# A change to a kernel

A Trainium2 kernel in raw Bass. Each change is traced through the code before it is run; then its result is given, and at the end why.

## The inputs

The reference program's inputs, by name, type and shape:

~~~text
x: float32 [8, 64, 224, 224]
L0_conv_W_id: float32 [64, 64, 3, 3]
L0_conv_b_id: float32 [64]
L0_conv_W_dl: float32 [64, 64]
L0_conv_b_dl: float32 [64]
L0_conv_W_al: float32 [64, 64]
L0_conv_b_al: float32 [64]
L0_conv_W1_low: float32 [4, 64]
L0_conv_W2_low: float32 [64, 4]
L0_conv_W_dh: float32 [192, 192]
L0_conv_b_dh: float32 [192]
L0_conv_W_ah: float32 [192, 192]
L0_conv_b_ah: float32 [192]
L0_conv_W1_high: float32 [12, 192]
L0_conv_W2_high: float32 [192, 12]
L0_conv_W_enc: float32 [64, 256, 3, 3]
L0_conv_b_enc: float32 [64]
~~~

## The kernel

This version passes the check below. Parts that the changes do not touch are left out, as marked.

~~~python
from collections import namedtuple
from contextlib import ExitStack
import numpy as np
import concourse.bass as bass
from concourse import mybir
ALU = mybir.AluOpType
ACT = mybir.ActivationFunctionType
AX = mybir.AxisListType
F32 = mybir.dt.float32
F16 = mybir.dt.float16
B, C, H, W = 8, 64, 224, 224
HW = H * W
G = 32
P = 128
HALF = H // 2
EPS = 1e-5
TAPS = 9
WP = W + 2
R = 8
# ... lines 20 to 26 stand in the diff
NSET = 6
VR = 2 * R
LB = B - 1
CR = 8
NCH = HALF // CR
PER = CR // 2
ER = 8
NE = H // ER
EH = ER + 2
CH = 4
NTILE = W // 4
# ... lines 38 to 42 left out
EN = ER * W // 2
D_EVEN_AT = 6952
# ... lines 45 to 50 left out
SX = CR * W
ROWS = HR * P
DEC_LO = [-0.07576571478927333, -0.02963552764599851, 0.49761866763201545, 0.8037387518059161,
          0.29785779560527736, -0.09921954357684722, -0.012603967262037833, 0.0322231006040427]
DEC_HI = [-0.0322231006040427, -0.012603967262037833, 0.09921954357684722, 0.29785779560527736,
# ... lines 56 to 58 left out
NK = len(MX)
NF = 7
SUM_L = float(np.sum(DEC_LO) ** 3)
SUM_H = float(np.sum(DEC_LO) ** 2 * np.sum(DEC_HI))
NG = 2 * NF
NS1 = 2 * H + NG
# ... lines 65 to 71 stand in the diff
    system = np.array([at[m] * g[:, k] for m in range(4) for k in range(3)])
    wanted = np.array([[float(j == m + k) for j in range(NI)] for m in range(4) for k in range(3)])
    b = np.linalg.lstsq(system, wanted, rcond=None)[0]
    b[np.abs(b) < 1e-12] = 0.0
    b[5] /= STEP ** 3
    return b
def constants():
# ... lines 79 to 85 left out
    low, high = circulant(DEC_LO, 4) @ level2, circulant(DEC_HI, 4) @ level2
# ... lines 87 to 90 left out
    moved = np.concatenate([low.T @ basis.T, high.T @ basis.T], axis=1)
    fh = np.concatenate([low.T[:, :HR], moved[:, :NF], high.T[:, :HR], moved[:, NF:], low.T[:, HR:], high.T[:, HR:]], axis=1)
    fw = np.zeros((H, 2, NI, NTILE))
    bt = input_transform()
    for t in range(NTILE):
        for j in range(NI):
            if 0 <= 4 * t - 1 + j < W:
                fw[:, 0, :, t] += low[4 * t - 1 + j][:, None] * bt[:, j]
                fw[:, 1, :, t] += high[4 * t - 1 + j][:, None] * bt[:, j]
# ... lines 100 to 136 left out
def conv_preact(nc, t, out):
    x = t["x"]
    scratch = nc.dram_tensor("row_filtered", (2, HALF, H, P), F32, kind="Internal").ap()
    with ExitStack() as top:
        def sb(stack, name, shape, dt=F32):
            return stack.enter_context(nc.sbuf_tensor(name, shape, dt))
        def sem(stack, name):
            return stack.enter_context(nc.semaphore(name))
        ps = top.enter_context(nc.psum_tensor("ps", [P, 8, 512], F32))
        psum = [ps[:, i, :] for i in range(8)]
        partner = sb(top, "partner", [P, 3, P])
        mv_all = sb(top, "mv_all", [P, LB, 2])
        norm_all = sb(top, "norm_all", [P, B, 2])
        w_max = sb(top, "w_max", [P, 1])
        b_id = sb(top, "b_id", [P, 1])
        big = sb(top, "big", [P, 2 * ROWS])
        early, e_map = big[:, 0:2 * SX], big[:, 2 * SX:2 * ROWS]
        rows = [big[0:HALF, k * ROWS:k * ROWS + ROWS].rearrange("w (r s c) -> w r s c", r=HR, s=2) for k in range(2)]
        pool_of = sb(top, "pool_of", [P, C * W])
        e_max = sb(top, "e_max", [P, 4])
        einv = sb(top, "einv", [P, 1])
        emx = sb(top, "emx", [P, 7])
        unit = sb(top, "unit", [P, 1])
        shift = sb(top, "shift", [P, 4])
        rows_out = [sem(top, f"rows_out{k}") for k in range(2)]
        step_in = [sem(top, f"step_in{k}") for k in range(2)]
        with ExitStack() as mid:
            images, ahead = main(nc, x, t, out, ps, psum, sb, sem, top, pool_of, early, e_map, partner, mv_all, norm_all, w_max, unit)
            shared = [sb(mid, f"shared{k}", [P, NI * 3 * C]) for k in range(2)]
# ... lines 166 to 173 left out
            assert late + 4 * C <= ROWS
            xg = [pool_of[0:HALF, GS * g:GS * g + GS].rearrange("h (a c w) -> h a c w", a=2, c=CG) for g in range(NGR)]
            at = [0]
            def carve(lanes, n, dt, pattern, **sizes):
                v = pool_of[0:lanes, at[0]:at[0] + n]
                at[0] += n
                return (v if dt is F32 else v.bitcast(dt)).rearrange(pattern, **sizes)
            s_in = [carve(HALF, 2 * CH * P, F32, "w (h r e) -> w h r e", h=2, r=CH) for k in range(2)]
            scale_row = carve(P, C, F32, "p c -> p c")
            bias_row = carve(P, 2 * C, F32, "p (s c) -> p s c", s=2)
            halo_hl = carve(HALF, 2 * P, F16, "w (h k e) -> w h k e", h=2, k=2)
            assert at[0] <= 2 * GS
            fw = carve(HALF, 2 * 2 * VW, F16, "w (h b n) -> w h b n", h=2, b=2)
            assert at[0] <= 3 * GS
            s_hl = [carve(HALF, 2 * CH * P, F16, "w (h r k e) -> w h r k e", h=2, r=CH, k=2) for k in range(2)]
            in_second = at[0] - 2 * CH * P
            halo = pool_of[0:HALF, in_second:in_second + 2 * P].rearrange("w (h r e) -> w h r e", h=2, r=1)
            assert in_second + 2 * P <= 3 * GS <= at[0]
            inside = carve(P, 3 * NTILE, F16, "p (a b n) -> p a b n", a=3, b=2)
            spot = at[0]
            assert spot == D_EVEN_AT - 4 * MN and 3 * GS <= spot <= 4 * GS - 7 * C
            ab = carve(P, 4 * MN, F32, "p (k a n) -> p k a n", k=2, a=2)
            d_even = carve(P, 2 * EH * VW, F16, "p (b r s n) -> p b r s n", b=2, r=EH, s=2)
            bw = carve(P, 2 * C, F16, "p (i e) -> p i e", i=4)
            records7 = carve(P, NREC * 6, F32, "p (n k) -> p n k", k=6)
            assert at[0] <= SMALL_AT
# ... lines 200 to 208 left out
            sx = [early[:, SX // 2 * i:SX // 2 * i + SX // 2] for i in range(4)]
# ... lines 210 to 214 left out
            with ExitStack() as pre:
                u_sum = sb(pre, "u_sum", [HALF, 2, NG, C])
                mv = sb(pre, "mv", [HALF, C, 2])
# ... lines 218 to 222 left out
                c3 = {n: placed[n] if n in placed else sb(pre, n, list(t[n].shape)) for n in names}
                first = before_maps(nc, x, t, scratch, psum, sb, sem, rows, rows_out, step_in, xg, pool_of, spot, u_sum, mv, names, c3, partner, fw, halo, s_in,
                                    s_hl, halo_hl, shared, spare, w_max, b_id, scale_row, bias_row, norm_all, u32, b32, even,
                                    inside, e_max, einv, top, d_even, bw, link)
            maps = encoder(nc, x, t, scratch, rows[1], rows_out, step_in, ps, psum, sb, sem, top, weff, u32, b32, bn, b16, shift, inside, e_max, einv, b_id, early,
                           e_map, mv_all, fw, s_in, s_hl, halo_hl, d_even, ab, bw, records7, scale_row, bias_row, ahead, link)
# ... lines 229 to 260 left out
def shifted_rows(engine, v, bias_row):
    bias = bias_row[0:HALF, :, :].rearrange("w s c -> w (s c)").unsqueeze(1)
# ... lines 263 to 266 left out
def before_maps(nc, x, t, scratch, psum, sb, sem, rows, rows_out, step_in, xg, pool_of, spot, u_sum, mv, names, c3, partner, fw, halo, s_in,
# ... lines 268 to 270 left out
    with ExitStack() as s1:
# ... lines 272 to 277 left out
        root = sb(s1, "root", [P, 1])
# ... lines 279 to 288 left out
        diag = shared[1][0:C, 0:2 * C].rearrange("p (k c) -> p k c", k=2)
# ... lines 290 to 362 left out
        after = {"mean": 3, "variance": 9, "project": 15, "weigh": 23, "squeeze": 29, "excite": 33, "bias": 39,
                 "weights0": 45, "weights1": 49, "weights2": 53, "weights3": 57}
        stage_at = {n: s for s, n in after.items()}
        small, low_bank = psum[7], psum[6]
        def sync(sp):
            def load(k):
                wc, g = k // NGR, k % NGR
                for a, b, signal in ((0, 2, pair_in), (2, CG, group_in[0])) if k == 0 else ((0, CG, group_in[g]),):
                    for hc in range(2):
                        src = x[0, g * CG + a:g * CG + b, hc * HALF:hc * HALF + HALF, wc * HALF:wc * HALF + HALF]
                        sp.dma_start(xg[g][:, hc, a:b, :], src.rearrange("c h w -> h c w")).then_inc(signal, 16)
# ... lines 374 to 387 left out
            for s in range(2):
                sp.dma_start(w32[C * s:C * s + C, :, :], t["w_id"]).then_inc(w_in, 16)
# ... lines 390 to 423 left out
            for lane in (0, 32):
                sp.dma_start(b32[lane:lane + 6, :], brow.rearrange("a k y i e -> a (k y) (i e)")).then_inc(b32_in, 16)
# ... lines 426 to 431 left out
        def tensor(pe):
# ... lines 433 to 477 left out
            def bias():
# ... lines 479 to 545 left out
        def scalar(act):
            def excite():
# ... lines 548 to 551 left out
                act.activation(was_low, c3["wa_low"][:, :], ACT.Identity, scale=sg[0:C, 0:1]).then_inc(was_ready, 1)
                act.activation(bs[0:C, 0:1], c3["ba"][0:C, 0:1], ACT.Identity, scale=sg[0:C, 0:1]).then_inc(was_ready, 1)
# ... lines 554 to 558 left out
            def bias():
                act.wait_ge(sum_ready, 6)
                act.wait_ge(brow_zero, 1)
                for j, v in enumerate((-7 / 9, 14 / 9, 2 / 9, 28 / 27)):
                    act.activation(brow[:, 0, :, j, :], s_taps, ACT.Copy, scale=v).then_inc(brow_ready, 1)
                act.wait_ge(e_done, 1)
                for j, kx, v in ((0, 0, -1.0), (3, 2, -64 / 27)):
                    for n in range(2):
                        g = psum[6 + n][0:1, 0:CUT[n + 1] - CUT[n]].rearrange("p (y x e) -> p y x e", x=3, e=C)
                        act.activation(brow[:, 1, 2 * n:2 + n, j, :], g[:, :, kx, :], ACT.Copy, scale=v).then_inc(ends_ready, 1)
# ... lines 569 to 600 left out
        def vector(dve):
# ... lines 602 to 606 left out
            def spread(pairs):
# ... lines 608 to 622 left out
            def mean():
# ... lines 624 to 629 left out
                dve.tensor_tensor(dev[:, 0, :], dev[:, 0, :], mv[:, :, 1], ALU.add).then_inc(dev_ready, 1)
                step(dve.tensor_tensor_reduce(masked[:, 0, :], gm, c3["ident"][:, :], -1.0, 0.0, ALU.mult, ALU.add,
                                              neg_m[:, 0:1]))
            def variance():
# ... lines 634 to 636 left out
                dve.tensor_tensor_reduce(masked[:, 1, :], gvar.rearrange("p g a -> p (g a)"), c3["ident"][:, :],
                                         1.0, 0.0, ALU.mult, ALU.add, lane_var[:, 0:1]).then_inc(var_ready, 1)
            def second_project():
# ... lines 640 to 648 left out
                scale, shift = norm_all[:, 0, 0:1], norm_all[:, 0, 1:2]
# ... lines 650 to 665 left out
            def weigh():
# ... lines 667 to 672 left out
                dve.tensor_tensor(y[:, :], yd[:, :], yb[:, :], ALU.add).then_inc(y_ready, 1)
# ... lines 674 to 683 left out
            def bias():
# ... lines 685 to 771 left out
        def gpsimd(pool):
# ... lines 773 to 776 left out
            pool.tensor_tensor(root[:, :], lane_var[:, :], mhalf[:, :], ALU.pow).then_inc(root_ready, 1)
# ... lines 778 to 795 left out
def encoder(nc, x, t, scratch, rows_last, rows_out, step_in, ps, psum, sb, sem, top, weff, u32, b32, bn, b16, shift, inside, e_max, einv, b_id, early, e_map,
            mv_all,
            fw, s_in, s_hl, halo_hl, d_even, ab, bw, records, scale_row, bias_row, ahead, link):
    cleared, einv_ready, b32_in, act_rows, dve_rows, first_split, emx, _, _, spread_max, sx, stat_in, unit = link
    with ExitStack() as s4:
        d = [d_even, sb(s4, "d_odd", [P, 2, EH, 2, VW], F16)]
# ... lines 802 to 819 left out
        conv_done = sem(top, "conv_done")
# ... lines 821 to 827 left out
        map_done = sem(top, "map_done")
# ... lines 829 to 848 left out
        def part_of(n):
            v = e_map[:, n * EN:(n + 1) * EN] if n < NE else early[:, (n - NE) * EN:(n - NE + 1) * EN]
# ... lines 851 to 856 left out
        def sync(sp):
            def load(u):
                if u == HALF // CH - 1:
                    sp.wait_ge(rows_out[1], 80)
                sp.wait_ge(s_split, u - 3)
                for wc in range(2):
                    sp.dma_start(s_in[u % 2][:, wc, 0:rows_of(u), :].rearrange("w r e -> w (r e)"),
                                 scratch[wc, :, CH * u + 1:CH * u + 1 + rows_of(u), :].rearrange("w r e -> w (r e)"))\
                      .then_inc(step_in[u % 2], 16)
# ... lines 866 to 879 left out
            for u in (4, 5):
                load(u)
# ... lines 882 to 884 left out
            for step in range(NE):
                for i in range(CPS):
                    if i in (1, CPS - 1) and 2 * step + 6 + i // 2 // 3 < NU:
                        load(2 * step + 6 + i // 2 // 3)
# ... lines 889 to 891 left out
                    write(step + 1)
            sp.wait_ge(gen_done, tile_of(NE - 2, ER - 1))
            sp.wait_ge(aggregated, LB)
            ahead.weights_load(sp)
            for k in range(2):
# ... lines 897 to 902 stand in the diff
                if tile in (0, 1, 1 + CH):
                    pe.wait_ge(first_split, 1 + (tile + CH - 1) // CH)
                if tile == 1:
                    pe.wait_ge(act_rows, 5 * C // 2)
                    pe.wait_ge(dve_rows, 3 * C // 2)
# ... lines 908 to 938 left out
            def conv(step, bank, pair):
                n = step % 2
                for place, i in enumerate(pair):
# ... lines 942 to 944 left out
                    for k, (a, b, sw, ky) in enumerate(pieces):
                        if step == 0 and place == 0 and k == 0:
                            pe.wait_ge(cleared, 3)
                            pe.wait_ge(weights_high, PAIRS.index(pair) + 1)
                        if step == 0 and place == 0 and k == 12:
                            pe.wait_ge(weights_low, PAIRS.index(pair) + 1)
# ... lines 951 to 964 left out
            for step in range(NE):
# ... lines 966 to 976 left out
                if step == NE - 1:
                    pe.wait_ge(pads_set, 1)
                    ahead.clear(pe, d[1][:, 0, 2, :, :].rearrange("p s w -> p (s w)"), range(4))
                    ahead.spread_rows(pe)
# ... lines 981 to 983 left out
                if step == NE - 2:
                    pe.wait_ge(aggregated, LB)
                    ahead.partners(pe)
# ... lines 987 to 989 left out
                conv(step, 6, (3, 4)).then_inc(conv_done, 1)
                if step:
                    pe.wait_ge(z_done, step)
                conv(step, 4, (0, 5)).then_inc(conv_done, 1)
            ahead.conv_first(pe)
            pe.wait_ge(ab_done, NE)
            pe.wait_ge(z_done, NE)
            ahead.conv_rest(pe)
        def scalar(act):
# ... lines 999 to 1007 left out
            def put(step):
# ... lines 1009 to 1012 left out
                for k in range(4):
                    ins = act.activation(o[:, k, :], z_of(step)[:, k, :], ACT.Identity, scale=e_max[:, k:k + 1], bias=b_id[:, 0:1])
                ins.then_inc(map_done, 1)
            def scale(step):
# ... lines 1017 to 1024 left out
                for k in (3, 1, 2):
                    ins = act.activation(side[:, k, :], ab[:, k % 2, 1, :], ACT.Identity, scale=2.0 ** k, bias=shift[:, k:k + 1])
                ins.then_inc(scaled, 1)
            def positive(step):
                act.wait_ge(z_done, step + 1)
                act.activation(side_of(step), z_of(step), ACT.Relu, scale=99.0).then_inc(pos_done, 1)
            def copy_second(step):
                act.wait_ge(conv_done, 2 * step + 1)
# ... lines 1033 to 1036 left out
                act.activation(ab[:, 1, :, :], ps[:, 5:7, MN:2 * MN], ACT.Identity, bias=shift[:, 0:1]).then_inc(second_copied, 1)
            def high_weights(g):
                act.activation(of_nodes(weff[0], g), of_nodes(u32, g), ACT.Identity, scale=einv[:, 0:1]).then_inc(weights_high, 1)
            def full_weights(g):
                act.activation(of_nodes(u32, g), of_nodes(u32, g), ACT.Identity, scale=einv[:, 0:1]).then_inc(weights_full, 1)
            def bias():
                act.wait_ge(cleared, 3)
                act.activation(bw[0:6, :, :].rearrange("p i e -> p (i e)"), b32[0:6, :], ACT.Identity, scale=einv[0:6, 0:1])
                act.activation(b16[32:38, :], b32[32:38, :], ACT.Identity, scale=einv[32:38, 0:1])
                act.activation(bn[0:38, :], b32[0:38, :], ACT.Identity, scale=einv[0:38, 0:1]).then_inc(bias_high, 1)
            def inner_bias():
                act.wait_ge(bias_summed, 1)
                for k, v in enumerate((1 / 2, 17 / 6, -13 / 18, 371 / 54)):
                    act.activation(shift[:, k:k + 1], psum[7][:, P:P + 1], ACT.Copy, scale=v * 9 / 14).then_inc(shift_set, 1)
            def between(tile):
                if tile == 2:
                    act.wait_ge(einv_ready, 1)
                if tile == 10:
                    bias()
                if tile in (2, 7, 13):
                    high_weights((2, 7, 13).index(tile))
# ... lines 1058 to 1064 left out
            for step in range(NE):
                m = (step + 1) % 2
                if step:
                    act.wait_ge(conv_done, 2 * step)
# ... lines 1069 to 1096 left out
                if step == 0:
                    split_hi(5)
                    for k in range(4):
                        act.activation(e_max[:, k:k + 1], emx[:, 6:7], ACT.Copy, scale=0.01 * STEP ** k).then_inc(e_max_set, 1)
                if step == NE - 1:
                    ahead.high(act, 1)
                    scale(step)
                    ahead.full(act, 1)
# ... lines 1105 to 1108 left out
            act.wait_ge(map_done, NE)
        def vector(dve):
# ... lines 1111 to 1115 left out
            def stat(j):
# ... lines 1117 to 1123 left out
                ins = dve.bn_stats(records[:, 2 * (k % CHN) + i, :], sx[k % 4][:, i * NT:i * NT + NT])
# ... lines 1125 to 1129 left out
            def pairs(step):
                dve.wait_ge(second_copied, step + 1)
                dve.tensor_tensor(ab[:, 0, :, :], ps[:, 5:7, 0:MN], ab[:, 1, :, :], ALU.add)
                ins = dve.tensor_tensor(ab[:, 1, :, :], ps[:, 5:7, 0:MN], ab[:, 1, :, :], ALU.subtract)
                ins.then_inc(ab_done, 1)
            def outer(step):
                dve.wait_ge(z_part, step + 1)
                dve.wait_ge(conv_done, 2 * step + 2)
                z = z_of(step)
                dve.tensor_tensor(z[:, 0, :], psum[4][:, 0:MN], z[:, 0, :], ALU.add)
                dve.tensor_tensor(z[:, 3, :], psum[4][:, MN:2 * MN], z[:, 3, :], ALU.add).then_inc(z_done, 1)
            ahead.dummies(dve)
            for k in range(FIRST):
                lo(k, 0, 1 + k)
            for step in range(NE):
                m = (step + 1) % 2
                if step and step + 1 < NE:
                    dve.wait_ge(conv_done, 2 * step)
# ... lines 1148 to 1157 left out
                if step == NE - 1:
                    outer(step - 1)
                    dve.wait_ge(conv_done, 2 * NE - 2)
                    dve.wait_ge(carried, NE - 1)
                    dve.wait_ge(stat_used, NCK)
                    ahead.spread(dve)
                    ahead.pads(dve)
                    ahead.build(dve)
                    ahead.split(dve, 0)
# ... lines 1167 to 1169 left out
                if step == NE - 2:
                    ahead.norms(dve)
# ... lines 1172 to 1175 left out
            ahead.split(dve, 1)
            outer(NE - 1)
        def gpsimd(pool):
# ... lines 1179 to 1195 left out
            def inner(step):
# ... lines 1197 to 1204 left out
                pool.tensor_tensor(z[:, 0, :], ab[:, 0, 0, :], ab[:, 0, 1, :], ALU.add)
                pool.wait_ge(scaled, step + 1)
                for k in (3, 1, 2):
                    ins = pool.tensor_tensor(z[:, k, :], side[:, k, :], ab[:, k % 2, 0, :], ALU.add)
                ins.then_inc(z_part, 1)
            def both_rows(step):
                pool.wait_ge(map_done, step + 1)
                if step % NB in MINIMAL:
                    rows = e_map[:, step * EN:(step + 1) * EN].rearrange("p (g q w) -> p g q w", g=2, q=2)
                    pool.tensor_tensor(rows[:, :, 1, :], rows[:, :, 1, :], rows[:, :, 0, :], ALU.add).then_inc(map_summed, 1)
            def leaky(step):
                pool.wait_ge(pos_done, step + 1)
                pool.tensor_tensor(z_of(step), z_of(step), side_of(step), ALU.add).then_inc(leaky_done, 1)
# ... lines 1218 to 1233 left out
            for step in range(NE):
# ... lines 1235 to 1250 left out
                if step == NE - 2:
                    pool.wait_ge(gen_done, tile_of(NE - 2, ER - 1))
                    pool.wait_ge(stat_used, NCK)
                    pool.wait_ge(leaky_done, step)
                    ahead.edges(pool)
                    ahead.root(pool)
                    ahead.sets(pool)
            inner(NE - 1)
# ... lines 1259 to 1270 stand in the diff
            return tail[:, late[0] - n:late[0]]
        def f16_rows(v, rows):
            return v.bitcast(F16).rearrange("p (r w) -> p r w", r=rows)
        def pooled(at, n):
            return pool_of[:, at:at + n]
        def weights_of(v):
            return v.bitcast(F16).rearrange("p (h s k e) -> p h s k e", h=2, s=NSET, k=3)
        AT_HI0 = D_EVEN_AT
        AT_W0 = AT_HI0 + 3 * HI_N
# ... lines 1280 to 1303 stand in the diff
        small = [SMALL_AT]
        def tiny(n):
            small[0] += n
            assert small[0] <= C * W
            return pool_of[:, small[0] - n:small[0]]
        quad = tiny(8 * LB).rearrange("p (a j k) -> p a j k", a=4, k=2)
        gsum = tiny(2 * LB).rearrange("p (k j) -> p k j", k=2)
        gmean, gvar, half7, root = [tiny(LB) for _ in range(4)]
        dev, dev2 = [tiny(4 * LB).rearrange("p (a j) -> p a j", a=4) for _ in range(2)]
        newt = tiny(2 * LB).rearrange("p (k j) -> p k j", k=2)
        x_in = [sem(top, f"x_in{i}") for i in range(XS)]
        weights_in = sem(top, "weights_in")
# ... lines 1316 to 1326 left out
        sums_split = sem(top, "sums_split")
# ... lines 1328 to 1334 left out
        twice_ready = sem(top, "twice_ready")
        m1_done = sem(top, "m1_done")
        b_seeded = sem(top, "b_seeded")
# ... lines 1338 to 1341 left out
        stored = [sem(top, f"stored{i}") for i in range(2)]
        partners_done = sem(top, "partners_done5")
        chain = sem(top, "chain")
        var_ready = sem(top, "var_ready5")
        root_ready = sem(top, "root_ready5")
        normed = sem(top, "normed")
# ... lines 1348 to 1354 stand in the diff
        def direct(j):
            return divmod(j, len(DIRECT))[0], DIRECT[j % len(DIRECT)]
        def minimal(j):
            return divmod(j, len(MINIMAL))[0], MINIMAL[j % len(MINIMAL)]
        def place_d(j):
            return 2 * j - 1 if j else 0
        def place_w(j):
            return min(2 * j + 2, ND + NW - 1)
        def band_at(k):
            return minimal(k // 2 - 1 + k % 2) if k == ND + NW - 1 or k and k % 2 == 0 else direct((k + 1) // 2)
        def fill_of(i, b):
            if b == TOP:
                return 2 * i if i else 1
            return 2 * i + 3 if i < B - 1 else 2 * B
        def load(sp, k):
            if k >= ND + NW:
                return
            i, b = band_at(k)
            if k >= XS:
                sp.wait_ge(split_done, k - XS + 1)
            for s in (1, 0):
                lo_row, hi_row = 0, RH
                if b == TOP and s == 0:
                    lo_row = 1
                if b == BOTTOM and s == 1:
                    hi_row = RH - 1
                row0 = HALF * s + R * b - 1
                sp.dma_start(xs[k % XS][C * s:C * s + C, lo_row * W:hi_row * W],
                             x[i, :, row0 + lo_row:row0 + hi_row, :].rearrange("c h w -> c (h w)")).then_inc(x_in[k % XS], 16)
        def landed(engine, k):
# ... lines 1385 to 1391 stand in the diff
        def high(act, j):
            i, b = direct(j)
            k = place_d(j)
            landed(act, k)
            if b == TOP:
# ... lines 1397 to 1399 left out
            act.activation(x_hi[j % 2][:, :, 1:1 + W], xs[k % XS].rearrange("p (r w) -> p r w", w=W), ACT.Identity,
                           scale=norm_all[:, i, 0:1], bias=norm_all[:, i, 1:2]).then_inc(hi_ready, 1)
        def full(act, j):
            i, b = direct(j)
            v = xs[place_d(j) % XS]
            act.activation(v, v, ACT.Identity, scale=norm_all[:, i, 0:1], bias=norm_all[:, i, 1:2]).then_inc(full_ready, 1)
        def split(dve, j):
            i, b = direct(j)
# ... lines 1408 to 1410 left out
            ins = dve.tensor_tensor(x_lo[p][:, :, 1:1 + W], xs[place_d(j) % XS].rearrange("p (r w) -> p r w", w=W),
                                    x_hi[p][:, :, 1:1 + W], ALU.subtract)
            if b == TOP:
# ... lines 1414 to 1416 left out
                ins = dve.memset(x_lo[p][up, 0, :], 0.0)
            ins.then_inc(split_done, 1)
        def seed_direct(act, j, g):
            i, b = direct(j)
            if j:
                act.wait_ge(g_read, 2 * j - 1 + g)
            act.activation(g_bank[g], e_rows[:, :, b, g, :, :].rearrange("p r q w -> p r (q w)"), ACT.Identity,
                           scale=lane(r_out, i), bias=lane(mean_r, i)).then_inc(g_seeded, 1)
        def first_seed(act):
# ... lines 1426 to 1428 left out
        def pads(dve):
            for p in range(2):
                for buf in (x_hi[p], x_lo[p]):
                    dve.memset(buf[:, :, 0:1], 0.0)
                    dve.memset(buf[:, :, WP - 1:WP], 0.0).then_inc(pads_set, 1)
        def dummies(dve):
            dve.memset(half7, -0.5).then_inc(dummies_set, 1)
        def norms(dve):
# ... lines 1437 to 1445 left out
            step(dve.tensor_reduce(gsum[:, 0, :], quad[:, :, :, 0].rearrange("p a j -> p j a"), AX.X, ALU.add))
# ... lines 1447 to 1451 left out
            step(dve.tensor_tensor(dev[:, :, :], dev2[:, :, :], quad[:, :, :, 1], ALU.add))
            step(dve.tensor_reduce(gsum[:, 1, :], dev[:, :, :].rearrange("p a j -> p j a"), AX.X, ALU.add))
            dve.tensor_scalar(gvar[:, :], gsum[:, 1, :], 0.25, EPS, ALU.mult, ALU.add).then_inc(var_ready, 1)
            dve.wait_ge(root_ready, 1)
            step(dve.tensor_tensor(newt[:, 0, :], root[:, :], root[:, :], ALU.mult))
            step(dve.tensor_tensor(newt[:, 1, :], newt[:, 0, :], gvar[:, :], ALU.mult))
            step(dve.tensor_scalar(newt[:, 0, :], newt[:, 1, :], -0.5, 1.5, ALU.mult, ALU.add))
            step(dve.tensor_tensor(norm_all[:, 1:B, 0], root[:, :], newt[:, 0, :], ALU.mult))
            step(dve.scalar_tensor_tensor(norm_all[:, 1:B, 1], gmean[:, :], -1.0, norm_all[:, 1:B, 0], ALU.mult, ALU.mult))
# ... lines 1461 to 1467 left out
            dve.tensor_scalar(mean_r2, mean_r, 2.0, None, ALU.mult)
            dve.tensor_scalar(v_half, v_one, 0.5, None, ALU.mult)
            dve.tensor_scalar(v_neg, v_one, -0.5, None, ALU.mult)
            dve.wait_ge(weights_in, 48)
            for i in range(B):
                ins = dve.tensor_scalar(diag[:, i, :], ident[0:C, :], r_out[0:C, i:i + 1], None, ALU.mult)
            ins.then_inc(normed, 1)
        def partners(pe):
# ... lines 1476 to 1479 left out
        def spread_rows(pe):
            pe.wait_ge(normed, 1)
            pe.matmul(psum[7][:, 0:B * C], unit[0:C, 0:1].broadcast_to((C, P)), diag.rearrange("p i e -> p (i e)"), start=True, stop=True)\
              .then_inc(rows_spread, 1)
        def spread(dve):
            dve.wait_ge(rows_spread, 1)
            dve.tensor_copy(r_rows.rearrange("p i e -> p (i e)"), psum[7][:, 0:B * C]).then_inc(building, 1)
        def sets(pool):
            count = [0]
            def step(ins):
                count[0] += 1
# ... lines 1491 to 1497 stand in the diff
            step(pool.tensor_tensor(of(4), of(3), of(1), ALU.subtract))
# ... lines 1499 to 1512 stand in the diff
                ins = dve.scalar_tensor_tensor(v[:, s, 1, :], ident, lane(a, i), v[:, s, 1, :], ALU.mult, ALU.add)
            ins.then_inc(building, 1)
            dve.wait_ge(building, n + 2)
            hi, lo = [wt[i % 2][:, k, 3 * h:3 * h + 3, :, :].rearrange("p s k e -> p (s k e)") for k in range(2)]
            w32 = v.rearrange("p s k e -> p (s k e)")
            dve.tensor_copy(hi, w32).then_inc(building, 1)
            dve.wait_ge(building, n + 3)
            dve.tensor_tensor(lo, w32, hi, ALU.subtract).then_inc(building, 1)
            dve.wait_ge(building, n + 4)
            dve.sem_inc(building, 1)
        def build(dve):
            for h in range(2):
                build_part(dve, 0, h)
        def clear(pe, data, banks):
            for k in banks:
                mm = pe.matmul(psum[k][:, 0:NT], data[:, 0:P], data[:, 0:NT], start=True, stop=True)
            mm.then_inc(banks_set, 1)
        def product(pe, i, s, v, rows_of, bank, last):
            for kx in range(3):
                for h, u in ((0, 0), (1, 0), (0, 1)):
                    for r in range(2):
                        lanes = slice(C * r, C * r + C)
                        for k in range(2):
                            mm = pe.matmul(psum[bank + r][C * k:C * k + C, 0:NT], wt[i % 2][lanes, h, s, kx, :],
                                           v[u][lanes, rows_of(k), kx:kx + W], start=False, stop=last and kx == 2 and u == 1, skip_group_check=True)
            return mm
        def row(pe, j, g, ky):
            i, b = direct(j)
            return product(pe, i, ky, (x_hi[j % 2], x_lo[j % 2]), lambda k: slice(4 * k + 2 * g + ky, 4 * k + 2 * g + ky + 2), 2 * g, ky == 2)
        def first_direct(pe, j):
            pe.wait_ge(split_done, place_d(j) + 1)
            pe.wait_ge(g_seeded, 2 * j + 1)
            if direct(j)[1] == TOP:
                pe.wait_ge(building, 10 * direct(j)[0] + 11)
# ... lines 1547 to 1557 left out
        def product_m2(pe, j):
            pe.wait_ge(sums_split, j + 1)
            pe.wait_ge(a_seeded, j + 1)
            sums_product(pe, j, 4, lambda k: slice(12 + 2 * k, 14 + 2 * k)).then_inc(m2_done, 1)
        def product_m1(pe, j):
            pe.wait_ge(twice_ready, j + 1)
            sums_product(pe, j, 3, lambda k: slice(8 + 2 * k, 10 + 2 * k)).then_inc(m1_done, 1)
        def product_m0(pe, j):
            pe.wait_ge(b_seeded, j + 1)
# ... lines 1567 to 1570 left out
        def conv_first(pe):
# ... lines 1572 to 1574 left out
        def conv_rest(pe):
            clear(pe, x_hi[0].rearrange("p r w -> p (r w)"), range(4, 8))
            last_direct(pe, 0)
        def edges(pool):
            pool.memset(xs[0][up, 0:W], 0.0).then_inc(filled, 1)
        def root_of(pool):
            pool.wait_ge(dummies_set, 1)
            pool.wait_ge(var_ready, 1)
            pool.tensor_tensor(root, gvar, half7, ALU.pow).then_inc(root_ready, 1)
        def sync(sp):
            def store(i, b, p):
                for s in range(2):
                    for k in range(2):
                        row0 = HALF * s + R * b + 4 * k
                        sp.dma_start(out[i, :, row0:row0 + 4, :].rearrange("c h w -> c (h w)"),
                                     stage[p][C * k:C * k + C, s, :, :].rearrange("c g n -> c (g n)")).then_inc(stored[p], 16)
            def store_direct(j):
                sp.wait_ge(g_read, 2 * j + 2)
                store(*direct(j), 0)
            def store_minimal(j):
# ... lines 1595 to 1608 stand in the diff
        def scalar(act):
            def diffs_high(j):
                i, b = minimal(j)
                act.wait_ge(diffs_ready, j + 1)
                if j:
                    act.wait_ge(odd_done, j)
                act.activation(v_hi[:, 0:R, 1:1 + W], xs[place_w(j) % XS][:, 0:R * W].rearrange("p (r w) -> p r w", w=W), ACT.Identity,
                               scale=norm_all[:, i, 0:1]).then_inc(diffs_hi, 1)
            def sums_high(j):
                i, b = minimal(j)
                act.wait_ge(sums_ready, j + 1)
                if j:
                    act.wait_ge(m1_done, j)
                act.activation(v_hi[:, R:VR, 1:1 + W], sums.rearrange("p (r w) -> p r w", w=W), ACT.Identity,
                               scale=norm_all[:, i, 0:1]).then_inc(sums_hi, 1)
            def double(j):
                i, b = minimal(j)
# ... lines 1626 to 1632 stand in the diff
                if j:
                    act.wait_ge(stored[1], 64 * j)
                act.activation(stage[1][:, :, :, 0:W], a_bank.rearrange("p r (g w) -> p r g w", g=2), ACT.Identity,
                               scale=lane(m_out, i)).then_inc(even_read, 1)
            def seed_minimal(j):
                i, b = minimal(j)
                if j:
                    act.wait_ge(even_read, j)
                act.activation(a_bank.rearrange("p r (g w) -> p r g w", g=2), e_rows[:, :, b, :, 0, :], ACT.Identity,
                               scale=lane(r_out, i), bias=lane(mean_r, i)).then_inc(a_seeded, 1)
            act.wait_ge(banks_set, 2)
            for q in range(-1, NW):
                if q >= 0:
                    diffs_high(q)
                if q >= 0 and q + 2 < ND:
                    high(act, q + 2)
                if q >= 0:
                    double(q)
                if q >= 0 and q + 2 < ND:
                    full(act, q + 2)
                if q + 2 < ND:
                    seed_direct(act, q + 2, 0)
                if q + 1 < NW:
                    sums_high(q + 1)
                if q >= 0:
                    even_rows(q)
                if q + 1 < NW:
                    seed_minimal(q + 1)
                if q + 2 < ND:
                    seed_direct(act, q + 2, 1)
        def vector(dve):
# ... lines 1664 to 1669 stand in the diff
                v = xs[k % XS].rearrange("p (r w) -> p r w", w=W)
                odd, even = v[:, 1:R:2, :], v[:, 2:R + 1:2, :]
                half = [sums[:, CH * W * h:CH * W * h + CH * W].rearrange("p (r w) -> p r w", w=W) for h in range(2)]
                dve.scalar_tensor_tensor(half[0], odd, lane(neg_two, i), even, ALU.add, ALU.add)
                dve.tensor_tensor(half[1], even, odd, ALU.subtract).then_inc(sums_ready, 1)
            def differences(j):
                v = xs[place_w(j) % XS]
                dve.wait_ge(sums_ready, j + 1)
                dve.tensor_tensor(v[:, 0:R * W], v[:, 0:R * W], v[:, 2 * W:RH * W], ALU.subtract).then_inc(diffs_ready, 1)
            def sums_low(j):
                i, b = minimal(j)
                dve.wait_ge(sums_hi, j + 1)
                dve.scalar_tensor_tensor(v_lo[:, R:VR, 1:1 + W], sums.rearrange("p (r w) -> p r w", w=W), norm_all[:, i, 0:1],
                                         v_hi[:, R:VR, 1:1 + W], ALU.mult, ALU.subtract).then_inc(sums_split, 1)
            def diffs_low(j):
                i, b = minimal(j)
                dve.wait_ge(diffs_hi, j + 1)
                dve.scalar_tensor_tensor(v_lo[:, 0:R, 1:1 + W], xs[place_w(j) % XS][:, 0:R * W].rearrange("p (r w) -> p r w", w=W),
                                         norm_all[:, i, 0:1], v_hi[:, 0:R, 1:1 + W], ALU.mult, ALU.subtract).then_inc(split_done, 1)
            def read_direct(j, g):
                i, b = direct(j)
                if j:
                    dve.wait_ge(stored[0], 64 * j)
                dve.wait_ge(g_done, 2 * j + g + 1)
                dve.tensor_scalar(stage[0][:, :, g, :], g_bank[g], lane(m_out, i), None, ALU.mult).then_inc(g_read, 1)
            def seed_odd(j):
                dve.wait_ge(m1_done, j + 1)
# ... lines 1697 to 1708 stand in the diff
            dve.wait_ge(banks_set, 2)
            for q in range(-1, NW):
                if q > 0:
# ... lines 1712 to 1722 stand in the diff
                    split(dve, q + 2)
                if q >= 0:
                    seed_odd(q)
                if q + 1 < NW:
                    differences(q + 1)
                    sums_low(q + 1)
                if q + 1 < ND:
                    read_direct(q + 1, 1)
            odd_rows(NW - 1)
        def tensor(pe):
            pe.wait_ge(v_pads_set, 4)
            for q in range(NW):
                j = q + 1
                if j < ND:
                    first_direct(pe, j)
                product_m2(pe, q)
                if j < ND:
                    middle_direct(pe, j)
                product_m1(pe, q)
                if j < ND:
# ... lines 1743 to 1745 left out
        def gpsimd(pool):
# ... lines 1747 to 1749 left out
            def fill_top(i):
                k = place_d(len(DIRECT) * i)
                pool.wait_ge(split_done, k - XS + 1)
                pool.memset(xs[k % XS][up, 0:W], 0.0).then_inc(filled, 1)
            def fill_bottom(i):
                k = place_w(len(MINIMAL) * i + len(MINIMAL) - 1)
                pool.wait_ge(split_done, k - XS + 1)
                pool.tensor_copy(xs[k % XS][dn, (RH - 1) * W:RH * W], mean[dn, i:i + 1].broadcast_to((C, W))).then_inc(filled, 1)
            for i in range(B):
                if i + 1 < B:
                    fill_top(i + 1)
# ... lines 1761 to 1767 stand in the diff
    from concourse.bass_utils import run_bass_kernel_spmd
    a = {k.replace("L0_conv_", ""): np.asarray(v) for k, v in inputs.items()}
    r1 = C // 16
    def columns(low, high):
        m = np.zeros((96, 3), np.float32)
        m[:C, 0], m[:, 1], m[:, 2] = low, high[:96], high[96:]
        return m
    enc = a["W_enc"].transpose(1, 2, 3, 0).reshape(4 * C, TAPS * C)
    arrays = dict(
        constants(),
        x=a["x"],
        w_id=a["W_id"].transpose(1, 2, 3, 0).reshape(C, TAPS, C),
# ... lines 1780 to 1798 left out
    out = nc.dram_tensor("out", (B, C, H, W), F32, kind="ExternalOutput").ap()
# ... lines 1800 to 1802 left out
~~~

## The check

Each version is built for the chip and then run in the instruction-level simulator with its race detector on. The run must end, and the outputs must be finite and agree with the reference within bounds. A version can fail by a data race, a semaphore race, a deadlock, NaN or inf, wrong values, a read of memory that it has not written, or a refusal by the build. The simulator fills memory that was never written with NaN and refuses most reads of bytes that still belong to an earlier tile.

## Change 1, to the kernel above

~~~diff
--- before.py
+++ after.py
@@ -20,7 +20,7 @@
 NB = HALF // R
 RH = R + 2
 NT = 2 * W
-XS = 3
+XS = 4
 NREC = HALF // 2
 MINIMAL = (2, 4, 6, 8, 10, 12, 13)
 DIRECT = tuple(b for b in range(NB) if b not in MINIMAL)
@@ -65,7 +65,7 @@
 SUBBAND = [1, 2, 3]
 Programs = namedtuple("Programs", "sync tensor scalar vector gpsimd")
 Link = namedtuple("Link", "cleared einv_ready b32_in act_rows dve_rows first_split emx emax_part emax_all spread_max sx stat_in unit")
-Ahead = namedtuple("Ahead", "load weights_load dummies pads norms spread build normed high full split edges root partners sets spread_rows clear first_seed conv_first conv_rest")
+Ahead = namedtuple("Ahead", "load weights_load dummies pads norms spread build normed high full split edges root partners sets keep first_kept spread_rows clear first_seed conv_first conv_rest")
 def input_transform():
     at = np.array([[p ** k for p in NODES] + [1.0 if k == 3 else 0.0] for k in range(4)])
     g = np.array([[p ** k for k in range(3)] for p in NODES] + [[0.0, 0.0, 1.0]])
@@ -897,6 +897,9 @@
                 ahead.load(sp, k)
             sp.wait_ge(conv_done, 2 * NE)
             ahead.load(sp, 2)
+            ahead.first_kept(sp)
+            sp.wait_ge(map_done, NE)
+            ahead.load(sp, 3)
         def tensor(pe):
             def gen(tile, lhs):
                 k = tile if tile < FIRST else (tile - FIRST) % ER
@@ -1259,12 +1262,14 @@
             leaky(NE - 1)
             both_rows(NE - 2)
             both_rows(NE - 1)
+            pool.wait_ge(conv_done, 2 * NE)
+            ahead.keep(pool)
         return Programs(sync, tensor, scalar, vector, gpsimd)
 def main(nc, x, t, out, ps, psum, sb, sem, top, pool_of, early, e_map, partner, mv_all, norm_all, w_max, unit):
     HI_N, V_N = RH * WP // 2, VR * WP // 2
     SET_N, TMP_N = NSET * 3 * C, NSET * 3 * C // 2
     with ExitStack() as s5:
-        tail = sb(s5, "tail", [P, RH * W + 4 * NT * 2 + V_N + SET_N + TMP_N])
+        tail = sb(s5, "tail", [P, RH * W + 4 * NT * 2 + V_N + SET_N + SET_N // 2])
         late = [0]
         def carve(n):
             late[0] += n
@@ -1280,24 +1285,24 @@
         AT_R = AT_W0 + SET_N
         AT_S = AT_R + B * C
         assert AT_S + 2 * CH * W <= SMALL_AT - NREC * 6
-        xs = [pooled(0, RH * W), pooled(RH * W, RH * W), carve(RH * W)]
-        base = pooled(2 * RH * W, SET_N).rearrange("p (s k e) -> p s k e", s=NSET, k=3)
-        twice = pooled(2 * RH * W + SET_N, 4 * W).rearrange("p (r n) -> p r n", r=2)
-        assert 2 * RH * W + SET_N + 4 * W <= D_EVEN_AT
+        xs = [pooled(0, RH * W), pooled(RH * W, RH * W), carve(RH * W), pooled(2 * RH * W, RH * W)]
+        assert 3 * RH * W <= D_EVEN_AT
         x_hi = [f16_rows(pooled(AT_HI0, HI_N), RH), f16_rows(pooled(AT_HI0 + 2 * HI_N, HI_N), RH)]
-        x_lo = [f16_rows(pooled(AT_HI0 + HI_N, HI_N), RH), f16_rows(early[:, RH * W:RH * W + HI_N], RH)]
+        x_lo = [f16_rows(pooled(AT_HI0 + HI_N, HI_N), RH), f16_rows(early[:, V_N:V_N + HI_N], RH)]
         sums = pooled(AT_S, 2 * CH * W)
-        first_made = sums[:, 0:TMP_N].rearrange("p (s k e) -> p s k e", s=NSET // 2, k=3)
+        made = sums[:, 0:TMP_N].rearrange("p (s k e) -> p s k e", s=NSET // 2, k=3)
         lanes_of = pooled(SMALL_AT - NREC * 6, C + 10 * B)
         ident = lanes_of[:, 0:C]
         inv, m_out, r_out, v_one, v_half, v_neg, neg_two, mean, mean_r, mean_r2 = [lanes_of[:, C + B * k:C + B * k + B] for k in range(10)]
-        diag = early[0:C, RH * W:RH * W + B * C].rearrange("p (i e) -> p i e", i=B)
+        diag = early[0:C, V_N:V_N + B * C].rearrange("p (i e) -> p i e", i=B)
         r_rows = pooled(AT_R, B * C).rearrange("p (i e) -> p i e", i=B)
         v_hi = f16_rows(early[:, 0:V_N], VR)
         stage = [carve(4 * NT).rearrange("p (s g n) -> p s g n", s=2, g=2) for k in range(2)]
         v_lo = f16_rows(carve(V_N), VR)
         wt = [weights_of(pooled(AT_W0, SET_N)), weights_of(carve(SET_N))]
-        made = carve(TMP_N).rearrange("p (s k e) -> p s k e", s=NSET // 2, k=3)
+        base = [v.rearrange("p (s k e) -> p s k e", s=NSET // 2, k=3) for v in (early[:, V_N + HI_N:V_N + HI_N + TMP_N], carve(TMP_N))]
+        early_base = xs[3][:, 0:TMP_N].rearrange("p (s k e) -> p s k e", s=NSET // 2, k=3)
+        twice = stage[1][:, :, :, W:NT]
         e_rows = e_map[:, 0:NE * EN].rearrange("p (r b g q w) -> p r b g q w", r=2, b=NB, g=2, q=2)
         g_bank = [ps[:, 2 * g:2 * g + 2, 0:NT] for g in range(2)]
         a_bank, b_bank = ps[:, 4:6, 0:NT], ps[:, 6:8, 0:NT]
@@ -1348,7 +1353,7 @@
         sets_made = sem(top, "sets_made")
         rows_spread = sem(top, "rows_spread")
         building = sem(top, "building")
-        built = sem(top, "built")
+        kept = sem(top, "kept")
         TOP, BOTTOM = 0, NB - 1
         up, dn = slice(0, C), slice(C, P)
         ND, NW = B * len(DIRECT), B * len(MINIMAL)
@@ -1385,7 +1390,7 @@
             engine.wait_ge(x_in[k % XS], 32 * (k // XS) + 32)
         def weights_load(sp):
             for s in range(2):
-                sp.dma_start(base[C * s:C * s + C, 0:3, :, :].rearrange("p s k e -> p (s k) e"), t["w_id"]).then_inc(weights_in, 16)
+                sp.dma_start(base[0][C * s:C * s + C, :, :, :].rearrange("p s k e -> p (s k) e"), t["w_id"]).then_inc(weights_in, 16)
             sp.dma_start(ident, t["ident"]).then_inc(weights_in, 16)
         def lane(v, i):
             return v[:, i:i + 1]
@@ -1491,7 +1496,7 @@
                 ins.then_inc(sets_made, 1)
                 pool.wait_ge(sets_made, count[0])
             def of(s):
-                return base[:, s, :, :].rearrange("p k e -> p (k e)")
+                return (base[0], early_base)[s // 3][:, s % 3, :, :].rearrange("p k e -> p (k e)")
             pool.wait_ge(weights_in, 48)
             step(pool.tensor_scalar(of(5), of(2), -1.0, None, ALU.mult))
             step(pool.tensor_tensor(of(3), of(0), of(2), ALU.add))
@@ -1499,14 +1504,21 @@
             step(pool.tensor_tensor(of(3), of(3), of(1), ALU.add))
             step(pool.tensor_scalar(of(4), of(4), 0.5, None, ALU.mult))
             step(pool.tensor_scalar(of(3), of(3), 0.5, None, ALU.mult))
+        def keep(pool):
+            pool.tensor_copy(base[1].rearrange("p s k e -> p (s k e)"), early_base.rearrange("p s k e -> p (s k e)")).then_inc(kept, 1)
+        def first_kept(sp):
+            sp.wait_ge(kept, 1)
+            sp.wait_ge(building, 11)
         def build_part(dve, i, h):
             n = 10 * i + 1 + 5 * h
-            v = made if i else first_made
+            v = made
             flat = v.rearrange("p s k e -> p (s k) e")
             if i == 0 and h == 0:
                 dve.wait_ge(sets_made, 6)
+            if i == 1 and h == 1:
+                dve.wait_ge(kept, 1)
             dve.wait_ge(building, n)
-            dve.tensor_tensor(flat, base[:, 3 * h:3 * h + 3, :, :].rearrange("p s k e -> p (s k) e"),
+            dve.tensor_tensor(flat, (base[h] if i or h == 0 else early_base).rearrange("p s k e -> p (s k) e"),
                               r_rows[:, i, :].unsqueeze(1).broadcast_to((P, 9, C)), ALU.mult).then_inc(building, 1)
             dve.wait_ge(building, n + 1)
             for s, a in (((1, v_one),), ((0, v_half), (1, v_neg)))[h]:
@@ -1595,14 +1607,14 @@
                 sp.wait_ge(even_read, j + 1)
                 sp.wait_ge(odd_read, 2 * j + 2)
                 store(*minimal(j), 1)
-            load(sp, 3)
-            load(sp, 4)
+            load(sp, XS)
+            load(sp, XS + 1)
             for q in range(NW):
                 store_direct(q)
                 if q:
                     store_minimal(q - 1)
-                load(sp, 2 * q + 5)
-                load(sp, 2 * q + 6)
+                load(sp, 2 * q + XS + 2)
+                load(sp, 2 * q + XS + 3)
             store_minimal(NW - 1)
             for p in range(2):
                 sp.wait_ge(stored[p], 64 * ND)
@@ -1626,7 +1638,8 @@
                 act.wait_ge(m2_done, j + 1)
                 if j:
                     act.wait_ge(b_seeded, j)
-                act.activation(twice, a_bank, ACT.Identity, scale=-2.0, bias=lane(mean_r2, i)).then_inc(twice_ready, 1)
+                    act.wait_ge(stored[1], 64 * j)
+                act.activation(twice, a_bank.rearrange("p r (g w) -> p r g w", g=2), ACT.Identity, scale=-2.0, bias=lane(mean_r2, i)).then_inc(twice_ready, 1)
             def even_rows(j):
                 i, b = minimal(j)
                 act.wait_ge(even_done, j + 1)
@@ -1664,6 +1677,8 @@
             def neighbour_sums(j):
                 i, b = minimal(j)
                 k = place_w(j)
+                if j:
+                    dve.wait_ge(sums_split, j)
                 landed(dve, k)
                 if b == BOTTOM:
                     dve.wait_ge(filled, fill_of(i, b))
@@ -1697,12 +1712,11 @@
                 dve.wait_ge(twice_ready, j + 1)
                 if j:
                     dve.wait_ge(odd_read, 2 * j)
-                dve.tensor_tensor(b_bank, a_bank, twice, ALU.add).then_inc(b_seeded, 1)
+                dve.tensor_tensor(b_bank.rearrange("p r (g w) -> p r g w", g=2), a_bank.rearrange("p r (g w) -> p r g w", g=2), twice, ALU.add).then_inc(b_seeded, 1)
             def odd_rows(j):
                 i, b = minimal(j)
                 dve.wait_ge(odd_done, j + 1)
-                if j:
-                    dve.wait_ge(stored[1], 64 * j)
+                dve.wait_ge(b_seeded, j + 1)
                 for r in range(2):
                     dve.scalar_tensor_tensor(stage[1][:, r, :, W:NT], b_bank[:, r, :].rearrange("p (g w) -> p g w", g=2), lane(m_out, i),
                                              e_rows[:, r, b, :, 1, :], ALU.mult, ALU.add).then_inc(odd_read, 1)
@@ -1712,11 +1726,12 @@
                     odd_rows(q - 1)
                 if q >= 0:
                     diffs_low(q)
+                i, b = direct(q + 1) if q + 1 < ND else (B, 0)
+                if i + 1 < B and b in DIRECT[2:4]:
+                    dve.wait_ge(sums_split, q + 1)
+                    build_part(dve, i + 1, DIRECT.index(b) - 2)
                 if q + 1 < NW:
                     neighbour_sums(q + 1)
-                i, b = direct(q + 1) if q + 1 < ND else (B, 0)
-                if i + 1 < B and b in DIRECT[2:4]:
-                    build_part(dve, i + 1, DIRECT.index(b) - 2)
                 if q + 1 < ND:
                     read_direct(q + 1, 0)
                 if q >= 0 and q + 2 < ND:
@@ -1761,7 +1776,7 @@
                 fill_bottom(i)
         ahead = Ahead(load=load, weights_load=weights_load, dummies=dummies, pads=pads, norms=norms, spread=spread, build=build,
                       normed=lambda act: act.wait_ge(normed, 1), high=high, full=full, split=split, edges=edges, root=root_of, partners=partners,
-                      sets=sets, spread_rows=spread_rows, clear=clear, first_seed=first_seed, conv_first=conv_first, conv_rest=conv_rest)
+                      sets=sets, keep=keep, first_kept=first_kept, spread_rows=spread_rows, clear=clear, first_seed=first_seed, conv_first=conv_first, conv_rest=conv_rest)
         return Programs(sync, tensor, scalar, vector, gpsimd), ahead
 def kernel(**inputs):
     import concourse.bacc as bacc
~~~

### Trace

1. The diff in order.
   - `XS = 4`: four `xs` slots, one more `x_in` semaphore; `Ahead` gains `keep`, `first_kept`.
   - Encoder sync: after `load(sp, 2)` come `first_kept`, `map_done` NE, `load(sp, 3)`. Encoder gpsimd: `conv_done` wait, then `keep`.
   - `tail` renames one term. `xs[3]` lies in `pool_of`. `x_lo[1]` and `diag` move in `early`. `base` splits into `base[0]` (early), `base[1]` (tail) and `early_base` (inside `xs[3]`). `made` becomes `sums`; `twice` becomes half of `stage[1]`.
   - `built` goes, `kept` comes.
   - `weights_load`, `of`, `build_part` follow the new places.
   - Store-loop loads shift by XS; `double`, `seed_odd`, `odd_rows`, `neighbour_sums` change waits and views; `build_part` moves ahead of `neighbour_sums`.

2. Space. RH*W = 2240, HI_N = 1130, V_N = 1808, SET_N = 1152, TMP_N = 576. The tail total is unchanged because SET_N // 2 = TMP_N; its carves are 2240 + 3584 + 1808 + 1152 + 576, exactly the size. `early` holds 2*SX = 3584 words: `v_hi` 0..1808, `x_lo[1]` 1808..2938, `base[0]` 2938..3514. It fits. `xs[3]` is 4480..6720 of `pool_of`, below D_EVEN_AT = 6952, so the assertion holds.

3. Does the moved `diag` (1808..2320) or `x_lo[1]` hit encoder data still in use? `part_of(n)` for n >= NE takes `early` in units of EN = 896. How far n runs is left out. The former `diag` at 2240..2752 was written in step NE-2 and the former `x_lo[1]` at 2240..3370 before `outer(NE - 1)`, which fits units 28 and 29 only, that is 0..1792. The new places start at 1808, above that. `diag` against `pads`: `spread` waits `rows_spread` before `pads` runs on VectorE, so the PE read of `diag` is over.

4. Does `base[0]` overwrite `sx[3]` (2688..3584)? `weights_load` stands after `sp.wait_ge(aggregated, LB)`. The same call loads `ident` over `records7`, so the aggregates have read all records, and the `bn_stats` that produced those records read `sx` earlier. The incrementing lines are left out; the printed structure orders it.

5. Sets. `of(0..2)` reads `base[0]`, filled for both 64-lane halves by the two DMAs counted in `weights_in` 48. The DMA shape is 64 x 9 x 64, equal to `w_id`. `of(3..5)` writes `early_base` at 4480..5056, bytes the former `base` also held, after the same `gen_done` and `stat_used` waits. `build_part(0, 0)` waits `sets_made` 6, and part (0, 1) reads `early_base` later on the same queue. Every set is written before it is read.

6. `keep`: Pool copies `early_base` to `base[1]` in the tail, SBUF to SBUF, legal for GpSimd. The tail shares bytes with encoder buffers. Pool has passed `both_rows(NE - 1)`, which waits `map_done` NE, and then `conv_done` 2*NE. So PE has read its weights and ScalarE has put the last map. The reader waits: `if i == 1 and h == 1: dve.wait_ge(kept, 1)`; later images follow it on the same queue.

7. `load(sp, 3)` overwrites 4480..6720, which held `s_hl`, `inside`, `ab` (6056..6952) and `early_base`. The last readers of `early_base` are `keep` (`kept` 1) and `build_part(0, 1)`. Building counts: `spread` 1, five per part, so 11 ends image 0, the value awaited. The last readers of `ab` are `inner(27)` and `scale(27)`, which come before `z_done`, `leaky_done` and `map_done` NE. All are covered, and no wait there depends on a later SP instruction.

8. Slot recycling at XS = 4. `load(k)` waits `split_done` k - 3. Order of k: 0, 1 by the encoder splits; at iteration q `diffs_low(q)` is k = 2q+2 and `split(q + 2)` is k = 2q+3, so the count follows k. Loads run 4, 5, then 2q+6, 2q+7: every k appears once (q = 0 gives 6, 7; q = 55 gives 116, 117, which return early at 112). At q, `load(2q+7)` waits `split_done` 2q+4, satisfied by `split(q + 2)` in VectorE iteration q, as with the old indices. `fill_top(1)`: k = 13 waits 10; `fill_bottom(0)`: k = 14 waits 11. Both are the previous tenant's count.

9. `twice` in `stage[1][:, :, :, W:NT]`. Does anything else touch it between write and read? `double(j)` now waits `stored[1]` 64*j (four DMAs of 16 per store) and `b_seeded` j. `seed_odd(j)` reads after `twice_ready`. `odd_rows(j)` writes after `b_seeded` j+1, so the read is complete. The dropped store wait is reached through `twice_ready`, which follows ScalarE's wait. `even_rows` writes 0:W, disjoint bytes. The store waits `odd_read` 2j+2.

10. Does that earlier store wait make a cycle? At q, ScalarE waits in `double(q)` for store q-1. SP needs `store_direct(q)`, whose `g_read` 2q+2 comes from VectorE iteration q-1, and loads up to 2q+5, whose `split_done` 2q+2 is `split(q + 1)`, also iteration q-1. Then `store_minimal(q - 1)` needs `even_read` q (ScalarE iteration q-1) and `odd_read` 2q, from `odd_rows(q - 1)`, the first VectorE action of iteration q. That needs `odd_done` q, from PE work seeded by `seed_odd(q - 1)`. Nothing needs `double(q)`. With q = 1 the chain is the same; with q = 55 the loads up to 2q+5 return early, and the rest of the chain is the same. No cycle.

11. Operands. `seed_odd` has three free dims r, g, w with one PSUM input, one SBUF input and an fp32 PSUM output. The Trainium skill's scalar-operand page gives the tensor-tensor layout three 3-D patterns, and its PSUM page allows at most one PSUM tensor input to VectorE; both hold.

12. `made` in `sums` for all images. At q = 1 (direct 2, b = 3) the build of image 1 starts after `sums_split` 2, that is after `sums_low(1)`, which itself waited for ScalarE's `sums_hi`. The build ends by waiting `building` n+4, the lo subtract, before `neighbour_sums(2)` writes `sums`. At the next, q = 2, the wait is `sums_split` 3, already issued by `sums_low(2)` in iteration 1. `wt[(i+1) % 2]`: before the build, `odd_rows(7i)` has waited `odd_done` 7i+1, so PE has left image i-1. At image 7 no further build occurs.

13. Semaphore counts. `kept` has one increment; `building` gains only an SP wait at 11, met by an ordered chain. `stored[1]` cannot advance past 64*j before ScalarE's wait, since store j needs `even_read` j+1.

14. Weighing. No fault stands. The riskiest access is `load(sp, 3)` over `ab` and `early_base`, closed by `first_kept` and `sp.wait_ge(map_done, NE)`; second is `base[0]` in `early`, resting on `aggregated` and on omitted `part_of` users. The forecast is that the version passes.

Verdict before the run: it passes the check (chance of passing: 85 in 100).

### Result

The version passed the check. It also gave the right result on a Trainium2 chip.

## Why change 1 passed

A near version failed with a data race:

~~~text
RaceCondition: Single-core race (core 0)
READ(d_odd) without proper synchronization with prior op WRITE(tail) which is Pool instruction #336, but this READ is only synchronized with Pool instructions through #330.
Prior Instruction I-41227 :  PL TensorScalarPtr wait:S[sets_made]>=5 out=[dt.float32@tail_set+8784:[[9360, 128], [1, 192]]] in=[dt.float32@tail_set+8784:[[9360, 128], [1, 192]], 0.5] op0=AluOpType.mult reverse0=False op1=AluOpType.bypass reverse1=False apply_transpose=False is_tensor_scalar_addr=False is_scalar_tensor_tensor=False is_tensor_tensor_scan=False negate_second_output=False  update:S[sets_made]++1
[cut]
~~~

From that version to this one (the hunks that bear on the fault; 5 others are left out):

~~~diff
--- before.py
+++ after.py
@@ -898,4 +898,5 @@
             sp.wait_ge(conv_done, 2 * NE)
             ahead.load(sp, 2)
+            ahead.first_kept(sp)
             sp.wait_ge(map_done, NE)
             ahead.load(sp, 3)
@@ -1262,4 +1263,6 @@
             both_rows(NE - 2)
             both_rows(NE - 1)
+            pool.wait_ge(conv_done, 2 * NE)
+            ahead.keep(pool)
         return Programs(sync, tensor, scalar, vector, gpsimd)
 def main(nc, x, t, out, ps, psum, sb, sem, top, pool_of, early, e_map, partner, mv_all, norm_all, w_max, unit):
@@ -1299,4 +1302,5 @@
         wt = [weights_of(pooled(AT_W0, SET_N)), weights_of(carve(SET_N))]
         base = [v.rearrange("p (s k e) -> p s k e", s=NSET // 2, k=3) for v in (early[:, V_N + HI_N:V_N + HI_N + TMP_N], carve(TMP_N))]
+        early_base = xs[3][:, 0:TMP_N].rearrange("p (s k e) -> p s k e", s=NSET // 2, k=3)
         twice = stage[1][:, :, :, W:NT]
         e_rows = e_map[:, 0:NE * EN].rearrange("p (r b g q w) -> p r b g q w", r=2, b=NB, g=2, q=2)
@@ -1493,5 +1497,5 @@
                 pool.wait_ge(sets_made, count[0])
             def of(s):
-                return base[s // 3][:, s % 3, :, :].rearrange("p k e -> p (k e)")
+                return (base[0], early_base)[s // 3][:, s % 3, :, :].rearrange("p k e -> p (k e)")
             pool.wait_ge(weights_in, 48)
             step(pool.tensor_scalar(of(5), of(2), -1.0, None, ALU.mult))
@@ -1501,4 +1505,9 @@
             step(pool.tensor_scalar(of(4), of(4), 0.5, None, ALU.mult))
             step(pool.tensor_scalar(of(3), of(3), 0.5, None, ALU.mult))
+        def keep(pool):
+            pool.tensor_copy(base[1].rearrange("p s k e -> p (s k e)"), early_base.rearrange("p s k e -> p (s k e)")).then_inc(kept, 1)
+        def first_kept(sp):
+            sp.wait_ge(kept, 1)
+            sp.wait_ge(building, 11)
         def build_part(dve, i, h):
             n = 10 * i + 1 + 5 * h
@@ -1507,6 +1516,8 @@
             if i == 0 and h == 0:
                 dve.wait_ge(sets_made, 6)
+            if i == 1 and h == 1:
+                dve.wait_ge(kept, 1)
             dve.wait_ge(building, n)
-            dve.tensor_tensor(flat, base[h].rearrange("p s k e -> p (s k) e"),
+            dve.tensor_tensor(flat, (base[h] if i or h == 0 else early_base).rearrange("p s k e -> p (s k) e"),
                               r_rows[:, i, :].unsqueeze(1).broadcast_to((P, 9, C)), ALU.mult).then_inc(building, 1)
             dve.wait_ge(building, n + 1)
~~~

The place most easily broken is the new home of `base[1]`, the last 576 words of `tail`. `main` allocates `tail`, but the encoder runs first, and in it at least part of these bytes belongs to `d_odd`, as the message shows. The near version's `of(s)` wrote `base[s // 3]` there during Pool's step NE - 2.

Its message names the write: the TensorScalarPtr multiplying by 0.5 at `tail_set+8784` over 192 elements, which is `of(3)`. 9360 - 576 = 8784 is the start of `base[1]`, and 192 is 3 * 64. The reader of `d_odd` is not named; it is likely the tensor engine, whose `conv` at step NE - 1 = 27 uses odd-step data. Nothing ordered the two.

Here `of` writes sets 3 to 5 to `early_base`, and `keep` copies them to `base[1]` only after `pool.wait_ge(conv_done, 2 * NE)`, when every `conv` has finished. `build_part(0, 1)` reads `early_base`; part (1, 1), the first reader of `base[1]`, waits `kept` 1. `first_kept` holds `load(sp, 3)` until `kept` 1 and `building` 11, so `early_base` survives both readers.

The deciding rule comes from the code and the message: a write to shared bytes must be ordered after the old owner's last use, read or write.

The trace in hindsight. Step 8's `k = 2q+2` for `diffs_low(q)` misses the last one: at q = 55 `place_w` caps it at 111, and the count still follows k. Step 6 decided it: it puts `keep` behind `conv_done` 2*NE and `map_done` NE and gives part (1, 1) its `kept` wait. It speaks only of "encoder buffers"; the message names `d_odd`. Step 7 closes the return path, and its count of 11 is right: 1 from `spread` plus 5 for each of two parts. The summary named the `load(sp, 3)` overwrite and `base[0]` in `early` as the riskiest and left out the write into `tail`, which is where the near version broke.

Steps 3 and 4 rested on left-out users of `early` and `records`, and step 7's 6056 on MN, which is not printed. The passing run, with the right result on the chip, settles these for this version.

To carry over. When a buffer of a later phase is carved over memory that an earlier phase still uses and is filled early, find the old owner's last use, read or write, and require the first write to wait for it; if the data is staged elsewhere, also check that the staging bytes stay held until the copy and every direct reader are done.
